# A change to a kernel

A Trainium2 kernel in raw Bass. Each change is traced through the code before it is run; then its result is given, and at the end why.

## The inputs

From the reference program:

~~~python
kernel_name = 'mk_dlrm_tower_d1_rec_r8_f0e18f'
~~~

The reference program's inputs, by name, type and shape:

~~~text
dense_ctx: float32 [512, 16]
ids: int32 [512, 50]
tbl_0: float32 [1250, 16]
tbl_1: float32 [125000, 16]
tbl_2: float32 [125000, 16]
tbl_3: float32 [125000, 16]
tbl_4: float32 [12500, 16]
tbl_5: float32 [125000, 16]
tbl_6: float32 [1000, 16]
tbl_7: float32 [1250, 16]
tbl_8: float32 [125000, 16]
tbl_9: float32 [1000, 16]
tbl_10: float32 [1000, 16]
tbl_11: float32 [125000, 16]
tbl_12: float32 [1250, 16]
tbl_13: float32 [1250, 16]
tbl_14: float32 [1250, 16]
tbl_15: float32 [125000, 16]
tbl_16: float32 [1000, 16]
tbl_17: float32 [1000, 16]
tbl_18: float32 [12500, 16]
tbl_19: float32 [125000, 16]
tbl_20: float32 [125000, 16]
tbl_21: float32 [1250, 16]
tbl_22: float32 [1250, 16]
tbl_23: float32 [12500, 16]
tbl_24: float32 [1250, 16]
tbl_25: float32 [12500, 16]
tbl_26: float32 [1000, 16]
tbl_27: float32 [1000, 16]
tbl_28: float32 [1000, 16]
tbl_29: float32 [1250, 16]
tbl_30: float32 [1250, 16]
tbl_31: float32 [125000, 16]
tbl_32: float32 [1250, 16]
tbl_33: float32 [1250, 16]
tbl_34: float32 [12500, 16]
tbl_35: float32 [12500, 16]
tbl_36: float32 [125000, 16]
tbl_37: float32 [125000, 16]
tbl_38: float32 [1250, 16]
tbl_39: float32 [1000, 16]
tbl_40: float32 [125000, 16]
tbl_41: float32 [12500, 16]
tbl_42: float32 [1000, 16]
tbl_43: float32 [12500, 16]
tbl_44: float32 [1000, 16]
tbl_45: float32 [125000, 16]
tbl_46: float32 [12500, 16]
tbl_47: float32 [1250, 16]
tbl_48: float32 [1250, 16]
tbl_49: float32 [12500, 16]
W_top1: float32 [1241, 512]
b_top1: float32 [512]
W_top2: float32 [512, 256]
b_top2: float32 [256]
W_top3: float32 [256, 1]
~~~

## The kernel

This version passes the check below.

~~~python
import itertools
from contextlib import ExitStack
import numpy as np
import concourse.bass as bass
from concourse import mybir
P = 128
B = 512
TILES = B // P
F = 50
D = 16
W = 2 * D
ROWS = [1250, 125000, 125000, 125000, 12500, 125000, 1000, 1250, 125000, 1000, 1000, 125000, 1250,
        1250, 1250, 125000, 1000, 1000, 12500, 125000, 125000, 1250, 1250, 12500, 1250, 12500, 1000,
        1000, 1000, 1250, 1250, 125000, 1250, 1250, 12500, 12500, 125000, 125000, 1250, 1000, 125000,
        12500, 1000, 12500, 1000, 125000, 12500, 1250, 1250, 12500]
R = 10
SMALL = [f for f in range(F) if ROWS[f] <= R * P]
LARGE = [f for f in range(F) if ROWS[f] > R * P]
SLOTS = SMALL + LARGE
NS = len(SMALL)
NL = len(LARGE)
H1 = 512
H2 = 256
Q = 4
QP = P // Q
SIDE = 64
HJ = QP // 2
J = HJ // 2
CH = 12
GC = CH + 1
XS = 1
YS = XS + CH
MS = YS + CH
HALF = NL // 2
UPPER = NS - 1
MID = UPPER + NS
LATE = MID + CH
COLS = LATE + CH - 1
WIDE = SIDE - 1
XB = COLS - WIDE
TAIL = 4
CUT = YS - TAIL
BC = 4
SC = 3
WC = 3 * SC
NBC = -(-NS // BC)
NWC = -(-NS // WC)
NSC = -(-NS // SC)
ROUND = 1.5 * 2 ** 23
TABLE_PARTS = [(0, SC), (SC, 3 * SC), (3 * SC, 6 * SC), (6 * SC, NS)]
def field_groups(size):
    return [(a, min(a + size, NS)) for a in range(0, NS, size)]
def build_tower(nc, quotients, ids, ids_t, extra, small, w1, w2, b2, w3, ident_in, iota_in, out, *tables):
    f32 = mybir.dt.float32
    bf16 = mybir.dt.bfloat16
    i32 = mybir.dt.int32
    ALU = mybir.AluOpType
    ACT = mybir.ActivationFunctionType
    AX = mybir.AxisListType
    ctx = ExitStack()
    with ctx:
        def sb(name, shape, dt=f32):
            return ctx.enter_context(nc.sbuf_tensor(name, shape, dt))
        def ps(name, shape):
            return ctx.enter_context(nc.psum_tensor(name, shape, f32))
        def sem(name):
            return ctx.enter_context(nc.semaphore(name))
        ids_sb = sb("ids_sb", [P, TILES, F], i32)
        ids_t_sb = sb("ids_t_sb", [NS, B], i32)
        ident = sb("ident", [P, P])
        iota = sb("iota", [P, 3 + R])
        table = sb("table", [P, NS, R * D])
        w1_sb = sb("w1_sb", [P, CH, H1])
        w2_sb = sb("w2_sb", [P, H1 // P, H2])
        b2_sb = sb("b2_sb", [1, H2])
        w3_sb = sb("w3_sb", [P, H2])
        ident_bf = sb("ident_bf", [P, P], bf16)
        quot_f = sb("quot_f", [NS, B])
        quot_t = sb("quot_t", [P, B], bf16)
        wide = sb("wide", [P, 2, NS * P], bf16)
        quot = sb("quot", [P, TILES, NS])
        rem = sb("rem", [P, TILES, NS])
        mask = sb("mask", [P, TILES, NS, R])
        onehot = sb("onehot", [P, 2, NS, P])
        square = sb("square", [P, BC * P])
        picked = sb("picked", [P, 3, SC, D, R])
        fixed = sb("fixed", [P, 2, 2 * NS - 1, W])
        moving = sb("moving", [P, TILES, MS, W])
        scols = sb("scols", [P, 2, QP, COLS])
        mcols = sb("mcols", [P, 2, QP, MS])
        blocks = sb("blocks", [P, 2, QP, MS, Q])
        z = sb("z", [P, TILES, CH, P])
        ones = sb("ones", [1, P])
        h1t = sb("h1t", [P, H1 // P, P])
        h2w = sb("h2w", [P, H2])
        y = sb("y", [P, TILES])
        gram = ps("gram", [P, Q, 512])
        p1 = ps("p1", [P, H1])
        pt = ps("pt", [P, BC * P])
        psm = ps("psm", [P, 2, 512])
        ids_loaded = sem("ids_loaded")
        ids_t_loaded = sem("ids_t_loaded")
        consts_loaded = sem("consts_loaded")
        tables_loaded = [sem(f"tables_loaded{n}") for n in range(len(TABLE_PARTS))]
        w1_loaded = sem("w1_loaded")
        w2_loaded = sem("w2_loaded")
        extra_loaded = sem("extra_loaded")
        cleared = sem("cleared")
        tail_gathered = sem("tail_gathered")
        mid_gathered = [sem(f"mid_gathered{t}") for t in range(TILES)]
        late_gathered = [sem(f"late_gathered{t}") for t in range(TILES)]
        quot_stored = sem("quot_stored")
        wide_loaded = [sem(f"wide_loaded{t}") for t in range(TILES)]
        selector_ready = sem("selector_ready")
        quot_ready = sem("quot_ready")
        ones_ready = sem("ones_ready")
        bcast_made = sem("bcast_made")
        bcast_used = sem("bcast_used")
        onehot_ready = sem("onehot_ready")
        squared = sem("squared")
        rows_made = sem("rows_made")
        rows_used = sem("rows_used")
        folded = sem("folded")
        padded = sem("padded")
        smalls_placed = sem("smalls_placed")
        small_cols = sem("small_cols")
        mid_cols = sem("mid_cols")
        late_cols = sem("late_cols")
        mid_upper = sem("mid_upper")
        late_upper = sem("late_upper")
        zeroed = [sem(f"zeroed{n}") for n in range(2)]
        cleaned = sem("cleaned")
        mid_blocks = [sem(f"mid_blocks{n}") for n in range(2)]
        late_blocks = [sem(f"late_blocks{n}") for n in range(2)]
        y_made = sem("y_made")
        x_made = sem("x_made")
        y_copied = [sem(f"y_copied{n}") for n in range(2)]
        x_copied = [sem(f"x_copied{n}") for n in range(2)]
        pair_copied = [sem(f"pair_copied{n}") for n in range(2)]
        sums_made = sem("sums_made")
        h1t_ready = sem("h1t_ready")
        tail_sums = [sem(f"tail_sums{k}") for k in range(H1 // P)]
        tail_ready = [sem(f"tail_ready{k}") for k in range(H1 // P)]
        p2_made = sem("p2_made")
        y_ready = sem("y_ready")
        stored = sem("stored")
        dve_step = sem("dve_step")
        block = ctx.enter_context(nc.Block())
        top_mask = iota[:, 2 + R:3 + R]
        def gram_out(bank, cols, j, a, b):
            g = gram[SIDE * (j // HJ):SIDE * (j // HJ) + cols, bank + j % HJ // J, 0:QP * GC]
            return g.rearrange("p (c q j) -> p c q j", c=GC, q=Q)[:, a:b, :, j % J]
        def diagonal(copy, t, q, a, b):
            return copy(blocks[QP * q:QP * (q + 1), t % 2, :, a:b, q], mcols[QP * q:QP * (q + 1), t % 2, :, a:b])
        def unload(copy, t, half, h, bank, a, b, chunk):
            g = gram[SIDE * half:SIDE * half + WIDE, bank:bank + 2, 0:QP * GC].rearrange("p n (c j) -> p c n j", c=GC)
            to = z[SIDE * h:SIDE * h + WIDE, t, chunk:chunk + (b - a) // 2, SIDE * half:SIDE * (half + 1)]
            return copy(to.rearrange("p k (n j) -> p k n j", n=2),
                        g[:, 1 + a:1 + b].rearrange("p (k h) n j -> p k h n j", h=2)[:, :, h])
        def unload_pair(copy, t, half):
            return copy(z[SIDE:SIDE + 1, t, 0, SIDE * half:SIDE * (half + 1)].rearrange("p (n j) -> p n j", n=2),
                        gram[SIDE * half:SIDE * half + 1, 0:2, 0:QP])
        def hidden_sums(t, k):
            if t < TILES - 1:
                return p1[:, P * k:P * (k + 1)]
            return (psm[:, 0, 0:P], psm[:, 1, 0:P], p1[:, 0:P], gram[:, 2, 0:P])[k]
        @block.sync
        def _(sp):
            sp.dma_start(ids_sb[:], ids).then_inc(ids_loaded, 16)
            sp.dma_start(ids_t_sb[:], ids_t).then_inc(ids_t_loaded, 16)
            sp.dma_start(iota[:], iota_in).then_inc(consts_loaded, 16)
            sp.dma_start(ident[:], ident_in).then_inc(consts_loaded, 16)
            for n, (a, b) in enumerate(TABLE_PARTS):
                sp.dma_start(table[:, a:b, :], small.rearrange("p (s c) -> p s c", s=NS)[:, a:b, :]
                             ).then_inc(tables_loaded[n], 16)
            sp.wait_ge(quot_ready, 1)
            sp.dma_start(quotients.rearrange("t (s b) -> s t b", s=NS),
                         quot_t[0:NS, :].rearrange("s (t b) -> s t b", t=TILES)).then_inc(quot_stored, 16)
            sp.wait_ge(quot_stored, 16)
            for t in range(1, 3):
                sp.dma_start(wide[:, t % 2, :], quotients[t:t + 1].to_broadcast([P, NS * P])
                             ).then_inc(wide_loaded[t], 16)
            sp.dma_start(w1_sb[:], w1.rearrange("p (c n) -> p c n", c=CH)).then_inc(w1_loaded, 16)
            for side in range(2):
                sp.dma_start(z[SIDE * side + WIDE:SIDE * (side + 1)], extra[side:side + 1]).then_inc(extra_loaded, 16)
            sp.dma_start(w2_sb[:], w2.rearrange("(k p) n -> p k n", p=P)).then_inc(w2_loaded, 16)
            sp.dma_start(b2_sb[:], b2).then_inc(w2_loaded, 16)
            sp.dma_start(w3_sb[:], w3.to_broadcast([P, H2])).then_inc(w2_loaded, 16)
            sp.wait_ge(onehot_ready, NBC + NWC)
            sp.dma_start(wide[:, 1, :], quotients[3:4].to_broadcast([P, NS * P])).then_inc(wide_loaded[3], 16)
            sp.wait_ge(y_ready, TILES)
            sp.dma_start(out.rearrange("(p t) o -> p (t o)", t=TILES), y[:]).then_inc(stored, 16)
            sp.wait_ge(stored, 16)
        @block.gpsimd
        def _(pool):
            pool.wait_ge(ids_loaded, 16)
            for t in range(TILES):
                for n in range(HALF):
                    nc.gpsimd.indirect_dma_start(
                        moving[:, t, YS + n, 0:D], None, tables[n],
                        bass.IndirectOffsetOnAxis(ap=ids_sb[:, t, NS + n:NS + n + 1], axis=0),
                    ).then_inc(mid_gathered[t], 16)
                for n in range(HALF):
                    nc.gpsimd.indirect_dma_start(
                        moving[:, t, XS + n, 0:D], None, tables[HALF + n],
                        bass.IndirectOffsetOnAxis(ap=ids_sb[:, t, NS + HALF + n:NS + HALF + n + 1], axis=0),
                    ).then_inc(tail_gathered if t == TILES - 1 and XS + n >= CUT else late_gathered[t], 16)
        @block.scalar
        def _(act):
            def zeros(shape):
                n, m = shape
                return moving[:, 0, 0, 0:D].unsqueeze(1).unsqueeze(1).to_broadcast([P, n, m, D])
            act.wait_ge(padded, 1)
            nc.scalar.copy(fixed[:, :, UPPER:, D:], zeros((2, NS))).then_inc(cleaned, 1)
            nc.scalar.copy(fixed[:, :, 0:UPPER, 0:D], zeros((2, UPPER))).then_inc(cleaned, 1)
            act.wait_ge(consts_loaded, 32)
            nc.scalar.copy(ident_bf[:], ident[:]).then_inc(selector_ready, 1)
            def onehots_first():
                for u, (a, b) in enumerate(field_groups(BC)):
                    act.wait_ge(bcast_made, u + 1)
                    if u >= 1:
                        act.wait_ge(onehot_ready, u)
                    nc.scalar.activation(square[:, 0:(b - a) * P], pt[:, 0:(b - a) * P], ACT.Square,
                                         bias=iota[:, 1 + R:2 + R]).then_inc(bcast_used, 1)
                    act.wait_ge(bcast_used, u + 1)
                    nc.scalar.activation(onehot[:, 0, a:b, :],
                                         square[:, 0:(b - a) * P].rearrange("p (f b) -> p f b", b=P),
                                         ACT.Relu, bias=1.0, scale=-1.0).then_inc(onehot_ready, 1)
            def onehots(t, u):
                a, b = field_groups(WC)[u]
                n = NWC * (t - 1) + u
                if u == 0:
                    act.wait_ge(wide_loaded[t], 16)
                    if t >= 2:
                        act.wait_ge(rows_made, NSC * (t - 1))
                nc.scalar.activation(onehot[:, t % 2, a:b, :],
                                     wide[:, t % 2, P * a:P * b].rearrange("p (f b) -> p f b", b=P), ACT.Square,
                                     bias=iota[:, 1 + R:2 + R]).then_inc(squared, 1)
                act.wait_ge(squared, n + 1)
                nc.scalar.activation(onehot[:, t % 2, a:b, :], onehot[:, t % 2, a:b, :],
                                     ACT.Relu, bias=1.0, scale=-1.0).then_inc(onehot_ready, 1)
            def place_smalls(t):
                act.wait_ge(folded, NSC * (t + 1))
                act.wait_ge(padded, 1)
                act.wait_ge(cleaned, 2)
                nc.scalar.copy(moving[:, t, YS:, D:], fixed[:, t % 2, UPPER:UPPER + CH, 0:D]).then_inc(smalls_placed, 1)
                nc.scalar.copy(moving[:, t, 0:YS, D:], fixed[:, t % 2, UPPER + CH + 1:, 0:D]).then_inc(smalls_placed, 1)
                if t >= 2:
                    act.wait_ge(small_cols, t - 1)
                nc.scalar.copy(fixed[:, t % 2, 0:UPPER, D:], fixed[:, t % 2, UPPER + 1:, 0:D]).then_inc(smalls_placed, 1)
            def raise_mid(t):
                act.wait_ge(mid_cols, t + 1)
                if t >= 2:
                    act.wait_ge(y_made, 2 * (t - 1))
                    act.wait_ge(x_made, 2 * (t - 1))
                act.wait_ge(zeroed[t % 2], 1)
                for q in range(2):
                    diagonal(nc.scalar.copy, t, q, YS, MS).then_inc(mid_blocks[0], 1)
                nc.scalar.activation(scols[:, t % 2, :, MID:LATE], mcols[:, t % 2, :, YS:], ACT.Copy,
                                     scale=top_mask).then_inc(mid_upper, 1)
            def raise_late(t, a, b):
                n = t + (2 if a else 1)
                act.wait_ge(late_cols, n)
                for q in range(2):
                    diagonal(nc.scalar.copy, t, q, a, b).then_inc(late_blocks[0], 1)
                first, last = max(a, XS), min(b, YS - 1)
                if a:
                    act.wait_ge(x_made, 2 * n - 2)
                nc.scalar.activation(scols[:, t % 2, :, LATE + first - XS:LATE + last - XS],
                                     mcols[:, t % 2, :, first:last], ACT.Copy, scale=top_mask).then_inc(late_upper, 1)
            def unload_y(t):
                act.wait_ge(y_made, 2 * (t + 1))
                for h in range(2):
                    unload(nc.scalar.copy, t, 0, h, 2, 0, CH, 0).then_inc(y_copied[0], 1)
            def unload_x(t, a, b):
                act.wait_ge(x_made, 2 * (t + (2 if a else 1)))
                for h in range(2):
                    unload(nc.scalar.copy, t, 0, h, 0, a, b, (CH + a) // 2).then_inc(x_copied[0], 1)
                if not a:
                    act.wait_ge(y_copied[0], 2 * (t + 1))
                    unload_pair(nc.scalar.copy, t, 0).then_inc(pair_copied[0], 1)
            def hidden(t):
                act.wait_ge(sums_made, t + 1)
                if t >= 1:
                    act.wait_ge(p2_made, t)
                nc.scalar.activation(h1t[:], p1[:].rearrange("p (k b) -> p k b", b=P), ACT.Relu).then_inc(h1t_ready, 1)
            def hidden_part(k):
                act.wait_ge(tail_sums[k], 1)
                if k == 0:
                    act.wait_ge(p2_made, TILES - 1)
                nc.scalar.activation(h1t[:, k, :], hidden_sums(TILES - 1, k), ACT.Relu).then_inc(tail_ready[k], 1)
            onehots_first()
            for u in range(NWC):
                onehots(1, u)
            place_smalls(0)
            raise_mid(0)
            unload_y(0)
            onehots(2, 0)
            raise_late(0, 0, YS)
            place_smalls(1)
            unload_x(0, 0, CH)
            onehots(2, 1)
            onehots(2, 2)
            nc.scalar.copy(blocks[:, 1].rearrange("p j s q -> p (j s q)").rearrange("p (n m d) -> p n m d", m=2, d=D),
                           zeros((QP * MS * Q // (2 * D), 2))).then_inc(zeroed[1], 1)
            raise_mid(1)
            unload_y(1)
            hidden(0)
            onehots(3, 0)
            place_smalls(2)
            raise_late(1, 0, YS)
            onehots(3, 1)
            unload_x(1, 0, CH)
            onehots(3, 2)
            raise_mid(2)
            hidden(1)
            unload_y(2)
            place_smalls(3)
            raise_late(2, 0, YS)
            unload_x(2, 0, CH)
            hidden(2)
            raise_mid(3)
            unload_y(3)
            raise_late(3, 0, CUT)
            unload_x(3, 0, CH - TAIL)
            raise_late(3, CUT, YS)
            unload_x(3, CH - TAIL, CH)
            hidden_part(0)
            hidden_part(2)
        @block.vector
        def _(dve):
            steps = [0]
            def step(ins):
                steps[0] += 1
                ins.then_inc(dve_step, 1)
                dve.wait_ge(dve_step, steps[0])
            nc.vector.memset(moving[:, :, 0, 0:D], 0.0).then_inc(padded, 1)
            nc.vector.memset(ones[:], 1.0).then_inc(ones_ready, 1)
            step(nc.vector.memset(quot_t[:], 0.0))
            nc.vector.memset(blocks[:, 0], 0.0).then_inc(zeroed[0], 1)
            dve.wait_ge(ids_t_loaded, 16)
            step(nc.vector.tensor_scalar(quot_f[:], ids_t_sb[:], -(R - 1) / 2, 1.0 / R, ALU.add, ALU.mult))
            nc.vector.tensor_scalar(quot_t[0:NS, :], quot_f[:], ROUND, -ROUND, ALU.add, ALU.add).then_inc(quot_ready, 1)
            dve.wait_ge(ids_loaded, 16)
            step(nc.vector.tensor_scalar(quot[:], ids_sb[:, :, 0:NS], -(R - 1) / 2, 1.0 / R, ALU.add, ALU.mult))
            step(nc.vector.tensor_scalar(quot[:], quot[:], ROUND, -ROUND, ALU.add, ALU.add))
            step(nc.vector.scalar_tensor_tensor(rem[:], quot[:], -float(R), ids_sb[:, :, 0:NS],
                                                ALU.mult, ALU.add))
            for r in range(R):
                ins = nc.vector.tensor_scalar(mask[:, :, :, r], rem[:], float(r), None, ALU.is_equal)
            step(ins)
            def fold(t, u):
                m = NSC * t + u
                a, b = field_groups(SC)[u]
                dve.wait_ge(rows_used, m + 1)
                if t >= 2 and u == 0:
                    dve.wait_ge(smalls_placed, 3 * (t - 1))
                nc.vector.tensor_reduce(fixed[:, t % 2, UPPER + a:UPPER + b, 0:D], picked[:, m % 3, 0:b - a], AX.X,
                                        ALU.add).then_inc(folded, 1)
            def pick(t, u):
                m = NSC * t + u
                a, b = field_groups(SC)[u]
                k = b - a
                dve.wait_ge(rows_made, m + 1)
                if m >= 3:
                    dve.wait_ge(folded, m - 2)
                nc.vector.tensor_tensor(picked[:, m % 3, 0:k],
                                        psm[:, m % 2, 0:k * R * D].rearrange("p (f r d) -> p f d r", r=R, d=D),
                                        mask[:, t, a:b, :].unsqueeze(2).to_broadcast([P, k, D, R]),
                                        ALU.mult).then_inc(rows_used, 1)
            def smalls(t, first, last):
                for u in range(first, last):
                    pick(t, u)
                    fold(t, u)
            def turn_smalls(t):
                dve.wait_ge(cleaned, 2)
                dve.wait_ge(smalls_placed, 3 * (t + 1))
                if t >= 2:
                    dve.wait_ge(y_made, 2 * (t - 1))
                    dve.wait_ge(x_made, 2 * (t - 1))
                nc.vector.transpose(scols[:, t % 2, :, 0:MID].rearrange("p j s -> p s j"),
                                    fixed[:, t % 2]).then_inc(small_cols, 1)
            def turn_mid(t):
                dve.wait_ge(mid_gathered[t], 16 * HALF)
                nc.vector.transpose(mcols[:, t % 2, :, YS:].rearrange("p j s -> p s j"),
                                    moving[:, t, YS:]).then_inc(mid_cols, 1)
                dve.wait_ge(zeroed[t % 2], 1)
                dve.wait_ge(mid_cols, t + 1)
                for q in range(2, Q):
                    diagonal(nc.vector.tensor_copy, t, q, YS, MS).then_inc(mid_blocks[1], 1)
            def turn_late(t, a, b):
                if a:
                    dve.wait_ge(tail_gathered, 16 * (b - a))
                else:
                    dve.wait_ge(late_gathered[t], 16 * (b - XS))
                nc.vector.transpose(mcols[:, t % 2, :, a:b].rearrange("p j s -> p s j"),
                                    moving[:, t, a:b]).then_inc(late_cols, 1)
                dve.wait_ge(late_cols, t + (2 if a else 1))
                for q in range(2, Q):
                    diagonal(nc.vector.tensor_copy, t, q, a, b).then_inc(late_blocks[1], 1)
            def unload_y(t):
                dve.wait_ge(y_made, 2 * (t + 1))
                for h in range(2):
                    unload(nc.vector.tensor_copy, t, 1, h, 2, 0, CH, 0).then_inc(y_copied[1], 1)
            def unload_x(t, a, b):
                dve.wait_ge(x_made, 2 * (t + (2 if a else 1)))
                for h in range(2):
                    unload(nc.vector.tensor_copy, t, 1, h, 0, a, b, (CH + a) // 2).then_inc(x_copied[1], 1)
                if not a:
                    dve.wait_ge(y_copied[1], 2 * (t + 1))
                    unload_pair(nc.vector.tensor_copy, t, 1).then_inc(pair_copied[1], 1)
            def hidden_part(k):
                dve.wait_ge(tail_sums[k], 1)
                dve.wait_ge(p2_made, TILES - 1)
                nc.vector.tensor_scalar(h1t[:, k, :], hidden_sums(TILES - 1, k), 0.0, None,
                                        ALU.max).then_inc(tail_ready[k], 1)
            def last_layer(t):
                if t == 0:
                    dve.wait_ge(w2_loaded, 48)
                dve.wait_ge(p2_made, t + 1)
                nc.vector.scalar_tensor_tensor(h2w[:], pt[:, H2 * (t % 2):H2 * (t % 2 + 1)], 0.0, w3_sb[:],
                                               ALU.max, ALU.mult, accum_out=y[:, t:t + 1]).then_inc(y_ready, 1)
            smalls(0, 0, NSC)
            smalls(1, 0, 1)
            turn_smalls(0)
            turn_mid(0)
            smalls(1, 1, 4)
            unload_y(0)
            smalls(1, 4, 6)
            turn_late(0, 0, YS)
            smalls(1, 6, NSC)
            turn_smalls(1)
            unload_x(0, 0, CH)
            smalls(2, 0, 3)
            turn_mid(1)
            smalls(2, 3, 5)
            unload_y(1)
            smalls(2, 5, 8)
            turn_late(1, 0, YS)
            smalls(2, 8, NSC)
            turn_smalls(2)
            unload_x(1, 0, CH)
            smalls(3, 0, 3)
            last_layer(0)
            turn_mid(2)
            smalls(3, 3, 5)
            unload_y(2)
            smalls(3, 5, NSC)
            turn_smalls(3)
            last_layer(1)
            turn_late(2, 0, YS)
            unload_x(2, 0, CH)
            dve.wait_ge(x_made, 4)
            nc.vector.memset(scols[:, 1, :, LATE + CUT - XS:], 0.0).then_inc(cleared, 1)
            turn_mid(3)
            last_layer(2)
            unload_y(3)
            turn_late(3, 0, CUT)
            unload_x(3, 0, CH - TAIL)
            turn_late(3, CUT, YS)
            unload_x(3, CH - TAIL, CH)
            hidden_part(1)
            hidden_part(3)
            last_layer(3)
        @block.tensor
        def _(pe):
            def broadcast(u):
                a, b = field_groups(BC)[u]
                if u >= 1:
                    pe.wait_ge(bcast_used, u)
                for f in range(a, b):
                    ins = nc.tensor.matmul(pt[:, (f - a) * P:(f - a + 1) * P], ident_bf[:, f:f + 1].to_broadcast([P, P]),
                                           quot_t[:, 0:P], start=True, stop=True)
                ins.then_inc(bcast_made, 1)
            def select(t, u):
                m = NSC * t + u
                a, b = field_groups(SC)[u]
                if m >= 2:
                    pe.wait_ge(rows_used, m - 1)
                pe.wait_ge(onehot_ready, -(-b // BC) if t == 0 else NBC + NWC * (t - 1) + -(-b // WC))
                for n, piece in enumerate(TABLE_PARTS):
                    if t == 0 and a == piece[0]:
                        pe.wait_ge(tables_loaded[n], 16)
                for f in range(a, b):
                    ins = nc.tensor.matmul(psm[:, m % 2, (f - a) * R * D:(f - a + 1) * R * D],
                                           onehot[:, t % 2, f, :], table[:, f, :], start=True, stop=True)
                ins.then_inc(rows_made, 1)
            def product_y(t):
                pe.wait_ge(small_cols, t + 1)
                pe.wait_ge(mid_upper, t + 1)
                for n in range(2):
                    pe.wait_ge(mid_blocks[n], 2 * (t + 1))
                    if t >= 1:
                        pe.wait_ge(y_copied[n], 2 * t)
                for j in range(HJ):
                    for half in range(2):
                        g = HJ * half + j
                        ins = nc.tensor.matmul(gram_out(2, WIDE, g, 1, GC), scols[:, t % 2, g, 0:WIDE],
                                               blocks[:, t % 2, g, YS:, :], start=True, stop=True)
                        if j == HJ - 1:
                            ins.then_inc(y_made, 1)
            def product_x(t, a, b):
                n = t + (2 if a else 1)
                pe.wait_ge(late_upper, n)
                if t == TILES - 1 and not a:
                    pe.wait_ge(cleared, 1)
                for half in range(2):
                    pe.wait_ge(late_blocks[half], 2 * n)
                    if t >= 1:
                        pe.wait_ge(x_copied[half], 2 * (n - 1))
                        pe.wait_ge(pair_copied[half], t + (1 if a else 0))
                for j in range(HJ):
                    for half in range(2):
                        g = HJ * half + j
                        ins = nc.tensor.matmul(gram_out(0, WIDE, g, a, b), scols[:, t % 2, g, XB:],
                                               blocks[:, t % 2, g, a:b, :], start=True, stop=True)
                        if j == HJ - 1:
                            ins.then_inc(x_made, 1)
            def chunk_sum(t, c, k, first, last):
                return nc.tensor.matmul(hidden_sums(t, k), w1_sb[:, c, P * k:P * (k + 1)], z[:, t, c, :],
                                        start=first, stop=last)
            def first_layer(t):
                for n in range(2):
                    pe.wait_ge(y_copied[n], 2 * (t + 1))
                if t == 0:
                    pe.wait_ge(w1_loaded, 16)
                    pe.wait_ge(extra_loaded, 32)
                else:
                    pe.wait_ge(h1t_ready, t)
                half = CH // 2
                whole = CH if t < TILES - 1 else CH - TAIL // 2
                order = [*range(1, half), 0, *range(half, CH)]
                for n, c in enumerate(order[:whole]):
                    if c == 0:
                        for side in range(2):
                            pe.wait_ge(pair_copied[side], t + 1)
                            pe.wait_ge(x_copied[side], 2 * (t + 1))
                    if n == 0 and whole == CH:
                        nc.tensor.matmul(p1[:], quot_t[SIDE:SIDE + 1, 0:P], quot_t[SIDE:SIDE + 1, :],
                                         start=True, stop=False)
                    for k in range(H1 // P):
                        ins = chunk_sum(t, c, k, n == 0 and whole < CH, n == CH - 1 and k == H1 // P - 1)
                    if n == CH - 1:
                        ins.then_inc(sums_made, 1)
                    yield
                for k in range(H1 // P if whole < CH else 0):
                    if k == 0:
                        for side in range(2):
                            pe.wait_ge(x_copied[side], 2 * (t + 2))
                    for c in order[whole:]:
                        ins = chunk_sum(t, c, k, False, c == CH - 1)
                    ins.then_inc(tail_sums[k], 1)
                yield
            def chunks(layer, count):
                for _ in range(count):
                    next(layer)
            def second_layer(t):
                if t == 0:
                    pe.wait_ge(w2_loaded, 48)
                    pe.wait_ge(bcast_used, NBC)
                if t >= 2:
                    pe.wait_ge(y_ready, t - 1)
                sums = pt[:, H2 * (t % 2):H2 * (t % 2 + 1)]
                nc.tensor.matmul(sums, ones[:], b2_sb[:], start=True, stop=False)
                if t < TILES - 1:
                    pe.wait_ge(h1t_ready, t + 1)
                for k in range(H1 // P):
                    if t == TILES - 1:
                        pe.wait_ge(tail_ready[k], 1)
                    ins = nc.tensor.matmul(sums, h1t[:, k, :], w2_sb[:, k, :],
                                           start=False, stop=(k == H1 // P - 1))
                ins.then_inc(p2_made, 1)
            def selections(t, first, last):
                for u in range(first, last):
                    select(t, u)
            pe.wait_ge(selector_ready, 1)
            pe.wait_ge(quot_ready, 1)
            pe.wait_ge(consts_loaded, 32)
            pe.wait_ge(ones_ready, 1)
            broadcast(0)
            broadcast(1)
            select(0, 0)
            broadcast(2)
            select(0, 1)
            broadcast(3)
            select(0, 2)
            broadcast(4)
            selections(0, 3, 5)
            broadcast(5)
            select(0, 5)
            broadcast(6)
            selections(0, 6, NSC)
            selections(1, 0, 4)
            product_y(0)
            selections(1, 4, 7)
            layer0 = first_layer(0)
            chunks(layer0, 2)
            select(1, 7)
            chunks(layer0, 1)
            select(1, 8)
            chunks(layer0, 2)
            product_x(0, 0, YS)
            selections(2, 0, 3)
            chunks(layer0, 2)
            select(2, 3)
            chunks(layer0, 2)
            select(2, 4)
            chunks(layer0, 2)
            product_y(1)
            chunks(layer0, 1)
            select(2, 5)
            layer1 = first_layer(1)
            chunks(layer1, 1)
            select(2, 6)
            chunks(layer1, 1)
            second_layer(0)
            select(2, 7)
            chunks(layer1, 2)
            select(2, 8)
            chunks(layer1, 1)
            product_x(1, 0, YS)
            select(3, 0)
            chunks(layer1, 2)
            select(3, 1)
            chunks(layer1, 1)
            select(3, 2)
            chunks(layer1, 2)
            select(3, 3)
            chunks(layer1, 1)
            select(3, 4)
            chunks(layer1, 1)
            product_y(2)
            second_layer(1)
            selections(3, 5, 7)
            layer2 = first_layer(2)
            chunks(layer2, 1)
            select(3, 7)
            chunks(layer2, 2)
            select(3, 8)
            chunks(layer2, 2)
            product_x(2, 0, YS)
            chunks(layer2, 7)
            second_layer(2)
            product_y(3)
            layer3 = first_layer(3)
            chunks(layer3, 5)
            product_x(3, 0, CUT)
            chunks(layer3, 2)
            product_x(3, CUT, YS)
            chunks(layer3, 4)
            second_layer(3)
def pair_index(i, j):
    return i * (2 * F - i - 1) // 2 + j - i - 1
def weight_rows():
    pairs = F * (F - 1) // 2
    bias, zero = pairs + D, pairs + D + 1
    rows = np.full((P, CH), zero)
    fixed = ([(i, False) for i in range(1, NS)] + [(i, True) for i in range(NS)] + [(i, True) for i in range(NS, F - 1)])
    for first, slots, chunk in ((0, range(YS, MS), 0), (XB, range(XS, YS), CH // 2)):
        for p in range(WIDE):
            i, up = fixed[first + p]
            for n, s in enumerate(slots):
                if up:
                    j = NS + s - YS if s >= YS else NS + HALF + s - XS
                else:
                    j = s - YS if s >= YS else CH + 1 + s
                if (j < i) if not up and s >= YS else (i < j):
                    rows[SIDE * (n % 2) + p, chunk + n // 2] = pair_index(*sorted((SLOTS[i], SLOTS[j])))
    rows[SIDE, 0] = pair_index(*sorted((SLOTS[CH], SLOTS[CH + 1])))
    rows[WIDE] = pairs + np.arange(CH)
    rows[P - 1, :D - CH + 1] = np.append(pairs + np.arange(CH, D), bias)
    return rows
def kernel(**inputs):
    import concourse.bacc as bacc
    from concourse.bass_utils import run_bass_kernel_spmd
    a = {k: np.asarray(v) for k, v in inputs.items()}
    w1 = np.concatenate([a["W_top1"], a["b_top1"][None], np.zeros((1, H1), np.float32)])
    order = np.arange(P).reshape(Q, Q, J).transpose(1, 0, 2).reshape(P)
    ids = a["ids"][:, SLOTS].reshape(P, TILES, F)[order]
    packed = [np.concatenate([a[f"tbl_{f}"].reshape(-1, R * D),
                              np.zeros((P - ROWS[f] // R, R * D), np.float32)]) for f in SMALL]
    dense = np.concatenate([a["dense_ctx"].reshape(P, TILES, D).transpose(2, 1, 0), np.ones((1, TILES, P), np.float32),
                            np.zeros((2 * CH - D - 1, TILES, P), np.float32)])
    arrays = {
        "ids": ids.reshape(P, TILES * F),
        "ids_t": ids[:, :, :NS].transpose(2, 1, 0).reshape(NS, B),
        "extra": dense.reshape(2, CH, TILES, P).transpose(0, 2, 1, 3).reshape(2, TILES * CH * P),
        "small": np.stack(packed, 1).reshape(P, NS * R * D),
        "w1": w1[weight_rows()].reshape(P, CH * H1),
        "w2": a["W_top2"],
        "b2": a["b_top2"][None],
        "w3": a["W_top3"].reshape(1, H2),
        "ident": np.eye(P, dtype=np.float32),
        "iota": np.concatenate([np.arange(P)[:, None], np.tile(np.arange(R), (P, 1)), -np.arange(P)[:, None],
                                (np.arange(P)[:, None] % W < D)], 1).astype(np.float32),
    }
    arrays = {f"in_{name}": np.ascontiguousarray(x) for name, x in arrays.items()}
    nc = bacc.Bacc("TRN2", target_bir_lowering=False, num_devices=1)
    args = []
    for name, x in arrays.items():
        args.append(nc.dram_tensor(name, x.shape, mybir.dt.from_np(x.dtype), kind="ExternalInput").ap())
    out = nc.dram_tensor("y_out", (B, 1), mybir.dt.float32, kind="ExternalOutput").ap()
    tabs = []
    for f in LARGE:
        arrays[f"tbl_{f}"] = x = np.ascontiguousarray(a[f"tbl_{f}"])
        tabs.append(nc.dram_tensor(f"tbl_{f}", x.shape, mybir.dt.from_np(x.dtype), kind="ExternalInput").ap())
    args[2] = args[2].rearrange("p (t c b) -> p t c b", c=CH, t=TILES)
    args[0] = args[0].rearrange("p (t f) -> p t f", t=TILES)
    quotients = nc.dram_tensor("quotients", (TILES, NS * P), mybir.dt.bfloat16, kind="Internal").ap()
    build_tower(nc, quotients, *args, out, *tabs)
    return run_bass_kernel_spmd(nc, [arrays], core_ids=[0]).results[0]["y_out"]
~~~

## The check

Each version is built for the chip and then run in the instruction-level simulator with its race detector on. The run must end, and the outputs must be finite and agree with the reference within bounds. A version can fail by a data race, a semaphore race, a deadlock, NaN or inf, wrong values, a read of memory that it has not written, or a refusal by the build. The simulator fills memory that was never written with NaN and refuses most reads of bytes that still belong to an earlier tile.

## Change 1, to the kernel above

~~~diff
--- before.py
+++ after.py
@@ -38,7 +38,7 @@
 COLS = LATE + CH - 1
 WIDE = SIDE - 1
 XB = COLS - WIDE
-TAIL = 4
+TAIL = 6
 CUT = YS - TAIL
 BC = 4
 SC = 3
@@ -122,7 +122,8 @@
         rows_used = sem("rows_used")
         folded = sem("folded")
         padded = sem("padded")
-        smalls_placed = sem("smalls_placed")
+        lower_placed = sem("lower_placed")
+        shifted = sem("shifted")
         small_cols = sem("small_cols")
         mid_cols = sem("mid_cols")
         late_cols = sem("late_cols")
@@ -239,33 +240,45 @@
                 act.wait_ge(squared, n + 1)
                 nc.scalar.activation(onehot[:, t % 2, a:b, :], onehot[:, t % 2, a:b, :],
                                      ACT.Relu, bias=1.0, scale=-1.0).then_inc(onehot_ready, 1)
-            def place_smalls(t):
+            def place_lower(t):
                 act.wait_ge(folded, NSC * (t + 1))
                 act.wait_ge(padded, 1)
+                nc.scalar.copy(moving[:, t, YS:, D:], fixed[:, t % 2, UPPER:UPPER + CH, 0:D]).then_inc(lower_placed, 1)
+                nc.scalar.copy(moving[:, t, 0:YS, D:], fixed[:, t % 2, UPPER + CH + 1:, 0:D]).then_inc(lower_placed, 1)
+            def shift(t):
+                act.wait_ge(folded, NSC * (t + 1))
                 act.wait_ge(cleaned, 2)
-                nc.scalar.copy(moving[:, t, YS:, D:], fixed[:, t % 2, UPPER:UPPER + CH, 0:D]).then_inc(smalls_placed, 1)
-                nc.scalar.copy(moving[:, t, 0:YS, D:], fixed[:, t % 2, UPPER + CH + 1:, 0:D]).then_inc(smalls_placed, 1)
                 if t >= 2:
                     act.wait_ge(small_cols, t - 1)
-                nc.scalar.copy(fixed[:, t % 2, 0:UPPER, D:], fixed[:, t % 2, UPPER + 1:, 0:D]).then_inc(smalls_placed, 1)
+                nc.scalar.copy(fixed[:, t % 2, 0:UPPER, D:], fixed[:, t % 2, UPPER + 1:, 0:D]).then_inc(shifted, 1)
+            def spread_mid(t):
+                act.wait_ge(mid_cols, t + 1)
+                if t >= 2:
+                    act.wait_ge(y_made, 2 * (t - 1))
+                act.wait_ge(zeroed[t % 2], 1)
+                for q in range(2):
+                    diagonal(nc.scalar.copy, t, q, YS, MS).then_inc(mid_blocks[0], 1)
             def raise_mid(t):
                 act.wait_ge(mid_cols, t + 1)
                 if t >= 2:
                     act.wait_ge(y_made, 2 * (t - 1))
                     act.wait_ge(x_made, 2 * (t - 1))
+                nc.scalar.activation(scols[:, t % 2, :, MID:LATE], mcols[:, t % 2, :, YS:], ACT.Copy,
+                                     scale=top_mask).then_inc(mid_upper, 1)
+            def spread_late(t, a, b):
+                act.wait_ge(late_cols, t + (2 if a else 1))
+                if t >= 2:
+                    act.wait_ge(x_made, 2 * (t - 1))
                 act.wait_ge(zeroed[t % 2], 1)
                 for q in range(2):
-                    diagonal(nc.scalar.copy, t, q, YS, MS).then_inc(mid_blocks[0], 1)
-                nc.scalar.activation(scols[:, t % 2, :, MID:LATE], mcols[:, t % 2, :, YS:], ACT.Copy,
-                                     scale=top_mask).then_inc(mid_upper, 1)
+                    diagonal(nc.scalar.copy, t, q, a, b).then_inc(late_blocks[0], 1)
             def raise_late(t, a, b):
-                n = t + (2 if a else 1)
-                act.wait_ge(late_cols, n)
-                for q in range(2):
-                    diagonal(nc.scalar.copy, t, q, a, b).then_inc(late_blocks[0], 1)
+                act.wait_ge(late_cols, t + (2 if a else 1))
+                if a:
+                    act.wait_ge(x_made, 2 * (t + 1))
+                elif t >= 2:
+                    act.wait_ge(x_made, 2 * (t - 1))
                 first, last = max(a, XS), min(b, YS - 1)
-                if a:
-                    act.wait_ge(x_made, 2 * n - 2)
                 nc.scalar.activation(scols[:, t % 2, :, LATE + first - XS:LATE + last - XS],
                                      mcols[:, t % 2, :, first:last], ACT.Copy, scale=top_mask).then_inc(late_upper, 1)
             def unload_y(t):
@@ -290,40 +303,54 @@
                     act.wait_ge(p2_made, TILES - 1)
                 nc.scalar.activation(h1t[:, k, :], hidden_sums(TILES - 1, k), ACT.Relu).then_inc(tail_ready[k], 1)
             onehots_first()
-            for u in range(NWC):
-                onehots(1, u)
-            place_smalls(0)
-            raise_mid(0)
-            unload_y(0)
+            onehots(1, 0)
+            onehots(1, 1)
+            onehots(1, 2)
+            place_lower(0)
+            shift(0)
             onehots(2, 0)
-            raise_late(0, 0, YS)
-            place_smalls(1)
-            unload_x(0, 0, CH)
-            onehots(2, 1)
-            onehots(2, 2)
             nc.scalar.copy(blocks[:, 1].rearrange("p j s q -> p (j s q)").rearrange("p (n m d) -> p n m d", m=2, d=D),
                            zeros((QP * MS * Q // (2 * D), 2))).then_inc(zeroed[1], 1)
+            onehots(2, 1)
+            spread_mid(0)
+            raise_mid(0)
+            raise_late(0, 0, YS)
+            onehots(2, 2)
+            spread_late(0, 0, YS)
+            unload_y(0)
+            shift(1)
+            onehots(3, 0)
+            place_lower(1)
+            unload_x(0, 0, CH)
+            onehots(3, 1)
+            onehots(3, 2)
             raise_mid(1)
+            spread_mid(1)
+            hidden(0)
             unload_y(1)
-            hidden(0)
-            onehots(3, 0)
-            place_smalls(2)
+            shift(2)
+            spread_late(1, 0, YS)
             raise_late(1, 0, YS)
-            onehots(3, 1)
+            place_lower(2)
             unload_x(1, 0, CH)
-            onehots(3, 2)
+            spread_mid(2)
             raise_mid(2)
+            shift(3)
+            place_lower(3)
             hidden(1)
             unload_y(2)
-            place_smalls(3)
+            spread_late(2, 0, YS)
             raise_late(2, 0, YS)
             unload_x(2, 0, CH)
+            raise_mid(3)
+            spread_mid(3)
             hidden(2)
-            raise_mid(3)
             unload_y(3)
+            spread_late(3, 0, CUT)
             raise_late(3, 0, CUT)
             unload_x(3, 0, CH - TAIL)
             raise_late(3, CUT, YS)
+            spread_late(3, CUT, YS)
             unload_x(3, CH - TAIL, CH)
             hidden_part(0)
             hidden_part(2)
@@ -354,7 +381,8 @@
                 a, b = field_groups(SC)[u]
                 dve.wait_ge(rows_used, m + 1)
                 if t >= 2 and u == 0:
-                    dve.wait_ge(smalls_placed, 3 * (t - 1))
+                    dve.wait_ge(lower_placed, 2 * (t - 1))
+                    dve.wait_ge(shifted, t - 1)
                 nc.vector.tensor_reduce(fixed[:, t % 2, UPPER + a:UPPER + b, 0:D], picked[:, m % 3, 0:b - a], AX.X,
                                         ALU.add).then_inc(folded, 1)
             def pick(t, u):
@@ -368,34 +396,51 @@
                                         psm[:, m % 2, 0:k * R * D].rearrange("p (f r d) -> p f d r", r=R, d=D),
                                         mask[:, t, a:b, :].unsqueeze(2).to_broadcast([P, k, D, R]),
                                         ALU.mult).then_inc(rows_used, 1)
-            def smalls(t, first, last):
+            def picks(t, first, last):
                 for u in range(first, last):
                     pick(t, u)
+            def folds(t, first, last):
+                for u in range(first, last):
                     fold(t, u)
             def turn_smalls(t):
                 dve.wait_ge(cleaned, 2)
-                dve.wait_ge(smalls_placed, 3 * (t + 1))
+                dve.wait_ge(shifted, t + 1)
                 if t >= 2:
                     dve.wait_ge(y_made, 2 * (t - 1))
                     dve.wait_ge(x_made, 2 * (t - 1))
                 nc.vector.transpose(scols[:, t % 2, :, 0:MID].rearrange("p j s -> p s j"),
                                     fixed[:, t % 2]).then_inc(small_cols, 1)
             def turn_mid(t):
+                dve.wait_ge(lower_placed, 2 * t + 1)
                 dve.wait_ge(mid_gathered[t], 16 * HALF)
+                if t >= 2:
+                    dve.wait_ge(mid_upper, t - 1)
+                    dve.wait_ge(mid_blocks[0], 2 * (t - 1))
                 nc.vector.transpose(mcols[:, t % 2, :, YS:].rearrange("p j s -> p s j"),
                                     moving[:, t, YS:]).then_inc(mid_cols, 1)
+            def spread_mid(t):
                 dve.wait_ge(zeroed[t % 2], 1)
                 dve.wait_ge(mid_cols, t + 1)
+                if t >= 2:
+                    dve.wait_ge(y_made, 2 * (t - 1))
                 for q in range(2, Q):
                     diagonal(nc.vector.tensor_copy, t, q, YS, MS).then_inc(mid_blocks[1], 1)
             def turn_late(t, a, b):
+                dve.wait_ge(lower_placed, 2 * (t + 1))
                 if a:
                     dve.wait_ge(tail_gathered, 16 * (b - a))
                 else:
                     dve.wait_ge(late_gathered[t], 16 * (b - XS))
+                if t >= 2 and not a:
+                    dve.wait_ge(late_upper, t - 1)
+                    dve.wait_ge(late_blocks[0], 2 * (t - 1))
                 nc.vector.transpose(mcols[:, t % 2, :, a:b].rearrange("p j s -> p s j"),
                                     moving[:, t, a:b]).then_inc(late_cols, 1)
+            def spread_late(t, a, b):
+                dve.wait_ge(zeroed[t % 2], 1)
                 dve.wait_ge(late_cols, t + (2 if a else 1))
+                if t >= 2:
+                    dve.wait_ge(x_made, 2 * (t - 1))
                 for q in range(2, Q):
                     diagonal(nc.vector.tensor_copy, t, q, a, b).then_inc(late_blocks[1], 1)
             def unload_y(t):
@@ -420,44 +465,92 @@
                 dve.wait_ge(p2_made, t + 1)
                 nc.vector.scalar_tensor_tensor(h2w[:], pt[:, H2 * (t % 2):H2 * (t % 2 + 1)], 0.0, w3_sb[:],
                                                ALU.max, ALU.mult, accum_out=y[:, t:t + 1]).then_inc(y_ready, 1)
-            smalls(0, 0, NSC)
-            smalls(1, 0, 1)
+            for u in range(5):
+                pick(0, u)
+                fold(0, u)
+            picks(0, 5, 7)
+            folds(0, 5, 7)
+            picks(0, 7, NSC)
+            pick(1, 0)
+            fold(0, 7)
+            pick(1, 1)
+            fold(0, 8)
+            pick(1, 2)
+            fold(1, 0)
             turn_smalls(0)
+            fold(1, 1)
             turn_mid(0)
-            smalls(1, 1, 4)
+            fold(1, 2)
+            picks(1, 3, 5)
+            spread_mid(0)
+            folds(1, 3, 5)
+            turn_late(0, 0, YS)
+            picks(1, 5, 7)
+            fold(1, 5)
+            spread_late(0, 0, YS)
+            pick(1, 7)
+            folds(1, 6, 8)
+            pick(1, 8)
             unload_y(0)
-            smalls(1, 4, 6)
-            turn_late(0, 0, YS)
-            smalls(1, 6, NSC)
+            fold(1, 8)
+            picks(2, 0, 2)
+            unload_x(0, 0, CH)
+            fold(2, 0)
+            pick(2, 2)
+            fold(2, 1)
             turn_smalls(1)
-            unload_x(0, 0, CH)
-            smalls(2, 0, 3)
+            fold(2, 2)
+            pick(2, 3)
+            fold(2, 3)
             turn_mid(1)
-            smalls(2, 3, 5)
+            picks(2, 4, 7)
+            fold(2, 4)
+            pick(2, 7)
+            fold(2, 5)
+            pick(2, 8)
+            fold(2, 6)
+            spread_mid(1)
+            fold(2, 7)
+            pick(3, 0)
+            fold(2, 8)
             unload_y(1)
-            smalls(2, 5, 8)
+            fold(3, 0)
             turn_late(1, 0, YS)
-            smalls(2, 8, NSC)
+            for u in range(1, 3):
+                pick(3, u)
+                fold(3, u)
             turn_smalls(2)
+            pick(3, 3)
+            spread_late(1, 0, YS)
+            last_layer(0)
+            fold(3, 3)
+            picks(3, 4, 6)
+            fold(3, 4)
             unload_x(1, 0, CH)
-            smalls(3, 0, 3)
-            last_layer(0)
             turn_mid(2)
-            smalls(3, 3, 5)
+            spread_mid(2)
+            fold(3, 5)
+            pick(3, 6)
+            fold(3, 6)
+            picks(3, 7, NSC)
+            folds(3, 7, NSC)
             unload_y(2)
-            smalls(3, 5, NSC)
-            turn_smalls(3)
             last_layer(1)
             turn_late(2, 0, YS)
+            turn_smalls(3)
+            spread_late(2, 0, YS)
             unload_x(2, 0, CH)
             dve.wait_ge(x_made, 4)
             nc.vector.memset(scols[:, 1, :, LATE + CUT - XS:], 0.0).then_inc(cleared, 1)
             turn_mid(3)
-            last_layer(2)
+            spread_mid(3)
             unload_y(3)
             turn_late(3, 0, CUT)
+            spread_late(3, 0, CUT)
+            last_layer(2)
             unload_x(3, 0, CH - TAIL)
             turn_late(3, CUT, YS)
+            spread_late(3, CUT, YS)
             unload_x(3, CH - TAIL, CH)
             hidden_part(1)
             hidden_part(3)
@@ -554,15 +647,19 @@
             def chunks(layer, count):
                 for _ in range(count):
                     next(layer)
-            def second_layer(t):
+            def second_sums(t):
+                return pt[:, H2 * (t % 2):H2 * (t % 2 + 1)]
+            def second_bias(t):
                 if t == 0:
                     pe.wait_ge(w2_loaded, 48)
                     pe.wait_ge(bcast_used, NBC)
-                if t >= 2:
-                    pe.wait_ge(y_ready, t - 1)
-                sums = pt[:, H2 * (t % 2):H2 * (t % 2 + 1)]
-                nc.tensor.matmul(sums, ones[:], b2_sb[:], start=True, stop=False)
+                else:
+                    pe.wait_ge(y_ready, t)
+                nc.tensor.matmul(second_sums(t), ones[:], b2_sb[:], start=True, stop=False)
+            def second_layer(t):
+                sums = second_sums(t)
                 if t < TILES - 1:
+                    second_bias(t)
                     pe.wait_ge(h1t_ready, t + 1)
                 for k in range(H1 // P):
                     if t == TILES - 1:
@@ -579,75 +676,56 @@
             pe.wait_ge(ones_ready, 1)
             broadcast(0)
             broadcast(1)
-            select(0, 0)
-            broadcast(2)
-            select(0, 1)
-            broadcast(3)
-            select(0, 2)
-            broadcast(4)
-            selections(0, 3, 5)
-            broadcast(5)
-            select(0, 5)
-            broadcast(6)
-            selections(0, 6, NSC)
-            selections(1, 0, 4)
+            for u in range(5):
+                select(0, u)
+                broadcast(u + 2)
+            selections(0, 5, NSC)
+            selections(1, 0, 7)
             product_y(0)
-            selections(1, 4, 7)
+            selections(1, 7, NSC)
+            select(2, 0)
+            product_x(0, 0, YS)
+            selections(2, 1, 3)
             layer0 = first_layer(0)
-            chunks(layer0, 2)
-            select(1, 7)
+            chunks(layer0, 4)
+            selections(2, 3, 5)
+            chunks(layer0, 3)
+            for u in range(5, NSC):
+                select(2, u)
+                chunks(layer0, 1)
+            select(3, 0)
             chunks(layer0, 1)
-            select(1, 8)
-            chunks(layer0, 2)
-            product_x(0, 0, YS)
-            selections(2, 0, 3)
-            chunks(layer0, 2)
-            select(2, 3)
-            chunks(layer0, 2)
-            select(2, 4)
-            chunks(layer0, 2)
             product_y(1)
-            chunks(layer0, 1)
-            select(2, 5)
+            select(3, 1)
+            second_layer(0)
+            select(3, 2)
             layer1 = first_layer(1)
+            chunks(layer1, 4)
+            selections(3, 3, 6)
+            product_x(1, 0, YS)
             chunks(layer1, 1)
-            select(2, 6)
+            select(3, 6)
             chunks(layer1, 1)
-            second_layer(0)
-            select(2, 7)
-            chunks(layer1, 2)
-            select(2, 8)
+            select(3, 7)
             chunks(layer1, 1)
-            product_x(1, 0, YS)
-            select(3, 0)
-            chunks(layer1, 2)
-            select(3, 1)
-            chunks(layer1, 1)
-            select(3, 2)
-            chunks(layer1, 2)
-            select(3, 3)
-            chunks(layer1, 1)
-            select(3, 4)
-            chunks(layer1, 1)
+            select(3, 8)
+            chunks(layer1, 5)
             product_y(2)
             second_layer(1)
-            selections(3, 5, 7)
             layer2 = first_layer(2)
-            chunks(layer2, 1)
-            select(3, 7)
-            chunks(layer2, 2)
-            select(3, 8)
-            chunks(layer2, 2)
+            chunks(layer2, 5)
             product_x(2, 0, YS)
             chunks(layer2, 7)
+            product_y(3)
             second_layer(2)
-            product_y(3)
             layer3 = first_layer(3)
-            chunks(layer3, 5)
+            chunks(layer3, 3)
             product_x(3, 0, CUT)
             chunks(layer3, 2)
+            second_bias(3)
+            chunks(layer3, 3)
             product_x(3, CUT, YS)
-            chunks(layer3, 4)
+            chunks(layer3, 2)
             second_layer(3)
 def pair_index(i, j):
     return i * (2 * F - i - 1) // 2 + j - i - 1
~~~

### Trace

1. The hunks, in order.
- `TAIL` 4 to 6: `CUT` = 13 − 6 = 7; touches the tail slices, `tail_gathered`, `whole`.
- `smalls_placed` becomes `lower_placed` (2 per tile) and `shifted` (1 per tile).
- ScalarE: `place_smalls` splits into `place_lower` and `shift`; the diagonal copies move to `spread_mid` and `spread_late` (`blocks`, `mid_blocks[0]`, `late_blocks[0]`); `raise_*` keep the `scols` writes.
- ScalarE schedule reordered; the zeroing of `blocks[:, 1]` moves earlier.
- `fold` waits on the two new semaphores.
- VectorE: `picks` and `folds` separate; `turn_smalls`, `turn_mid`, `turn_late` get new waits; `spread_*` are split off (`mid_blocks[1]`, `late_blocks[1]`).
- VectorE schedule reordered (`picked`, 3 slots; `psm`, 2 slots).
- TensorE: `second_bias` split off, waiting `y_ready >= t` (`pt`).
- TensorE schedule reordered.

2. Constants. The large fields are indices 1–5, 8, 11, 15, 18, 19, 20, 23, 25, 31, 34–37, 40, 41, 43, 45, 46, 49: NL = 24, NS = 26, HALF = 12. NSC = 9, NWC = 3, NBC = 7, YS = 13, MS = 25, UPPER = 25.

3. Does the `picked` ring survive the separation? `pick` writes `picked[:, m % 3, 0:k]` with m = 9t + u, after `dve.wait_ge(folded, m - 2)`. That needs the folds of m' = 0..m−3 to be done, so fold m−3 must stand earlier in the VectorE stream, because only VectorE increments `folded`. The stream, by m:
- Tile 0: pick/fold 0..4 alternate; picks 5, 6 (need 3, 4; five issued); folds 5, 6; picks 7, 8 (need 5, 6); pick 9 needs 7, seven issued; fold 7; pick 10 needs 8, eight issued; fold 8; pick 11 needs 9, nine issued.
- Folds 9, 10, 11 bring twelve; picks 12, 13 need 10, 11; folds 12, 13; picks 14, 15; fold 14 (fifteen); pick 16 needs 14; folds 15, 16; pick 17; fold 17 (eighteen).
- Picks 18, 19; fold 18; pick 20 needs 18; folds 19, 20; pick 21; fold 21 (twenty-two). `picks(2, 4, 7)`: m = 22, 23, 24 need 20, 21, 22. The last is met exactly. Fold 22; pick 25 needs 23; fold 23; pick 26 needs 24; folds 24, 25; pick 27 needs 25; fold 26.
- Tile 3 never runs more than two picks ahead of its folds.
The ring holds, and the folds stay in ascending m.

4. Is there a cycle in tile 0? ScalarE `onehots(2, 0)` needs `rows_made >= 9` and `wide_loaded[2]`, both independent of later ScalarE work. ScalarE then does `spread_mid(0)` (`mid_cols >= 1`; `turn_mid(0)` needs `lower_placed >= 1`, already issued), then `raise_late(0, 0, YS)` (`late_cols >= 1`). VectorE reaches `turn_late(0)` after picks 12, 13, which need selects (1,3), (1,4); these precede `product_y(0)`. `selections(1, 0, 7)` ends at m = 15, needing `rows_used >= 14`, pick 13. `product_y(0)` needs `mid_blocks[1] >= 2` from VectorE `spread_mid(0)`, placed after pick 13. Pick 16 needs select 16, after `product_y(0)`. `select(2, 0)` needs `onehot_ready >= 11` and pick 16. `product_x(0)` needs both `spread_late(0)`. Every wait is fed from upstream.

5. Tile 1. `onehots(3, 0)` needs `rows_made >= 18` and the SP load gated on `onehot_ready >= 10`. It overwrites `onehot[:, 1]`, whose last reader is select 17, covered by 18. ScalarE `shift(1)` needs `folded >= 18`; fold 17 follows VectorE `unload_y(0)`, fed by `y_made >= 2`. `selections(2, 1, 3)` (m = 19, 20) need picks 17, 18; then layer0 takes c = 1..4. `chunks(layer0, 3)` covers c = 5, 0, 6; c = 0 needs both `unload_x(0)`, which precede pick 22. Selects 23..27 need picks 21..25. `product_y(1)` needs VectorE `spread_mid(1)`, after pick 26. ScalarE `hidden(0)` follows `spread_mid(1)`; layer0 totals 4+3+4+1 = 12 chunks, so `sums_made` fires. No cycle here.

6. Tiles 2 and 3. `product_x(1)` follows select 32 (needs pick 30), and VectorE `spread_late(1)` follows pick 30. ScalarE `spread_late(1)` follows `shift(2)` (`folded >= 27`, `small_cols >= 1`). Picks 31, 32 come next, then `unload_x(1)`; layer1's c = 0 is its sixth chunk, after select 33 (needs pick 31). Select 34 needs pick 32, select 35 pick 33. `product_y(2)` needs ScalarE `spread_mid(2)`, issued before `shift(3)`. `hidden(1)` follows `place_lower(3)` (`folded >= 36`); fold 35 needs select 35, before `product_y(2)`. `second_layer(1)` needs `y_ready >= 1`, issued early. `product_y(3)` precedes `second_layer(2)`, and `last_layer(2)` now follows `spread_mid(3)`. `second_bias(3)` needs `y_ready >= 3`; `last_layer(2)` needs only `p2_made >= 3`. The streams terminate.

7. Layer3 counts. `whole` = 12 − 3 = 9: order 1..5, 0, 6, 7, 8, then one final yield, ten in all; 3+2+3+2 = 10. `unload_x(3, 0, 6)` reads gram columns 1..6, made by `product_x(3, 0, 7)`, and fills chunks 6..8. The tail fills chunks 9..11 from columns 7..12. `tail_gathered` counts XS+n ≥ 7: six DMAs, 96 = 16·(13−7); `late_gathered[3]` six, 16·(7−1). The memset covers `LATE+6:`, the columns the tail `raise_late` writes (first 7, last 12).

8. PSUM. Layer3 writes `psm` (last read by pick 35, upstream of `turn_smalls(3)`) and `gram` bank 2 after `y_copied >= 8`. `second_bias(3)` opens the `pt` bank after `last_layer(2)` completes, and no other `start=True` lands in that bank before `second_layer(3)`. The Trainium skill, "PSUM — Partial Sum Buffer", says two engines in one bank and quadrant collide; `y_ready >= t` keeps TensorE out while VectorE reads. `second_bias(0)` follows `bcast_used >= 7`.

9. Does `fixed` keep its write-after-read order? `fold(2, 0)` overwrites `fixed[:, 0, 25:28, 0:D]`, read by `turn_smalls(0)`, which increments only `small_cols`. `fold` waits on `rows_used >= 19`, `lower_placed >= 2`, `shifted >= 1`. `rows_used >= 19` implies select 18, after `product_y(0)` waited `small_cols >= 1`. For `fold(3, 0)`: `turn_smalls(1)` precedes pick 21; select 27 precedes `product_y(1)`, and neither `shifted >= 2` nor `lower_placed >= 4` carries `small_cols >= 2`. The order rests on `rows_used >= 28`, an increment from a later instruction of the same queue; the same skill page calls the VectorE queue strict FIFO. This is the weak point.

10. Do counting waits name the right increment? `turn_mid` waits `lower_placed >= 2t+1`, an intermediate value between two back-to-back ScalarE copies with no wait between them. Both increments come from one FIFO queue, the `YS:` copy first, so the count names the copy read. `turn_late` takes the even count. `late_upper`, `late_blocks` and `mid_*` rise in tile order on each engine.

11. `mcols`, `blocks`, `h2w`. `turn_mid(t)` waits for ScalarE's readers; VectorE's own `spread_mid(t−2)` is covered through `unload_y` waiting `y_made`. `zeroed` is waited in every spread. Successive `last_layer` writes are linked through `p2_made` and `y_ready`.

12. Weighing. No cycle, no count mismatch and no unwritten read was found. The riskiest accesses are `fold(3, 0)` over `turn_smalls(1)`'s input, closed by `dve.wait_ge(rows_used, m + 1)` with queue order, and the odd wait `lower_placed >= 2 * t + 1`. A pass is expected, with a residual chance of a reported race.

Verdict before the run: it passes the check (chance of passing: 66 in 100).

### Result

The version passed the check. It also gave the right result on a Trainium2 chip.

## Why change 1 passed

A near version failed with a data race:

~~~text
PsumBankConflict: PSUM bank conflict (core 0): DVE READ(pt) and the earlier PE WRITE(pt) both use PSUM bank 5, partitions 0-31, and nothing orders them: the earlier instruction is PE instruction #569 and engine DVE is only synchronized with PE instructions through #560.
Prior Instruction I-1672 :  PE Matmult wait:S[y_ready]>=2 out=[dt.float32@pt_set+256:[[512, 128], [1, 256]]] in=[dt.float32@b2_sb_set:[[256, 1], [1, 256]], dt.float32@ones_set:[[128, 1], [1, 128]]] start_tensor_calc=True stop_tensor_calc=False tile_size=(32, 128) tile_position=(0, 0) 
[cut]
~~~

From that version to this one:

~~~diff
--- before.py
+++ after.py
@@ -536,4 +536,5 @@
             folds(3, 7, NSC)
             unload_y(2)
+            last_layer(1)
             turn_late(2, 0, YS)
             turn_smalls(3)
@@ -547,9 +548,8 @@
             turn_late(3, 0, CUT)
             spread_late(3, 0, CUT)
+            last_layer(2)
             unload_x(3, 0, CH - TAIL)
-            last_layer(1)
             turn_late(3, CUT, YS)
             spread_late(3, CUT, YS)
-            last_layer(2)
             unload_x(3, CH - TAIL, CH)
             hidden_part(1)
@@ -654,6 +654,6 @@
                     pe.wait_ge(w2_loaded, 48)
                     pe.wait_ge(bcast_used, NBC)
-                if t >= 2:
-                    pe.wait_ge(y_ready, t - 1)
+                else:
+                    pe.wait_ge(y_ready, t)
                 nc.tensor.matmul(second_sums(t), ones[:], b2_sb[:], start=True, stop=False)
             def second_layer(t):
~~~

`pt` is `[P, BC * P]` fp32, 512 columns, so one PSUM bank holds both halves that `second_sums(t)` alternates between. The Trainium skill, "PSUM — Partial Sum Buffer", gives the rule: two engines in one bank and quadrant collide even at different addresses. The message agrees.

The change moves `second_bias(3)` early, ahead of the layer3 chunk that waits on `x_copied`. There `pe.wait_ge(y_ready, t)` is the only line holding that write until `last_layer(2)` has read `pt[:, 0:256]`.

The near version waited `y_ready >= t - 1`. I-1672 waits `y_ready>=2` and writes `pt_set+256`, so it is `second_bias(3)`. The read is `last_layer(2)`: on VectorE only `last_layer` reads `pt`, `last_layer(1)` has finished once `y_ready` is 2, and `last_layer(3)` waits for `p2_made >= 4`, which comes after the bias. The ids fit: #560 ends `product_x(3, 0, CUT)`, eight chunk matmuls follow, and #569 is the bias.

The original kernel also waits `t - 1`. There each `last_layer(t - 1)` stood before VectorE work that TensorE awaited first; for tile 3, `unload_y(3)` feeds the `y_copied` wait in `first_layer(3)`.

The stronger wait needs `last_layer(1)` earlier. In its place in the near version, after `unload_x(3, 0, CH - TAIL)`, it would depend on `product_x(3, 0, CUT)`, which follows `second_layer(2)`, and that forms a cycle (not run).

The trace in hindsight. Step 8 decided it: it found that `pt` is shared by bank and that `y_ready >= t` keeps TensorE out during VectorE's read. Step 6 confirmed that this wait can be met.

Step 9 is incomplete at "The order rests on `rows_used >= 28`": that wait does order the two, but it is not the only order. `fold(3, 0)` follows VectorE `unload_y(1)`, which waits `y_made >= 4`, and `product_y(1)` waited `small_cols >= 2`. A semaphore chain therefore also orders it after `turn_smalls(1)`. Step 12 likewise names only that wait in "closed by `dve.wait_ge(rows_used, m + 1)` with queue order", and it does not list `second_bias(3)` among the riskiest accesses.

Step 5 is loose at "both `unload_x(0)`, which precede pick 22": only VectorE's does. ScalarE's is in another queue and nothing orders it before pick 22; the chunk's wait is still met, because the waits ahead of that copy, such as `folded >= 18` and `x_made >= 2`, are fed by TensorE work issued before that chunk.

The detector accepted the odd wait `lower_placed >= 2 * t + 1` of step 10.

To carry over. When a matmul into one half of a double-buffered PSUM tensor moves earlier, compute whether both halves share a bank. If they do, check that it waits for the reader of the other half too, and that this reader can run before it.
